# A change to a kernel

A Trainium2 kernel in raw Bass. Each change is traced through the code before it is run; then its result is given, and at the end why.

## The inputs

From the reference program:

~~~python
kernel_name = 'mk_adaln_d2_jaxref_r8_3e0628'
~~~

The reference program's inputs, by name, type and shape:

~~~text
L0_attn_x: float32 [8, 512, 128]
L0_attn_w: float32 [128]
L0_attn_u: float32 [128]
L0_attn_time_mix_k: float32 [1, 1, 128]
L0_attn_time_mix_v: float32 [1, 1, 128]
L0_attn_time_mix_r: float32 [1, 1, 128]
L0_attn_Wk: float32 [128, 128]
L0_attn_Wv: float32 [128, 128]
L0_attn_Wr: float32 [128, 128]
L0_attn_Wo: float32 [128, 128]
L0_ffn_weight: float32 [128, 128]
L0_ffn_bias: float32 [128]
L0_c: float32 [8, 128]
L0_wmod: float32 [128, 768]
L1_attn_w_cq: float32 [128, 96]
L1_attn_g_qnorm: float32 [96]
L1_attn_w_dq_nope: float32 [96, 512]
L1_attn_w_dq_rope: float32 [96, 1024]
L1_attn_w_ckv: float32 [128, 32]
L1_attn_g_kvnorm: float32 [32]
L1_attn_w_dk_nope: float32 [32, 512]
L1_attn_w_dv: float32 [32, 512]
L1_attn_w_krope: float32 [128, 64]
L1_attn_w_imp: float32 [128, 1]
L1_attn_w_selk: float32 [128, 1536]
L1_attn_w_selv: float32 [128, 512]
L1_attn_w_wink: float32 [128, 1536]
L1_attn_w_winv: float32 [128, 512]
L1_attn_w_gate: float32 [128, 3]
L1_attn_w_proj: float32 [512, 128]
L1_ffn_wf: float32 [128, 128]
L1_ffn_uf: float32 [128, 128]
L1_ffn_bf: float32 [128]
L1_ffn_wi: float32 [128, 128]
L1_ffn_ui: float32 [128, 128]
L1_ffn_bi: float32 [128]
L1_ffn_wc: float32 [128, 128]
L1_ffn_uc: float32 [128, 128]
L1_ffn_bc: float32 [128]
L1_ffn_wo: float32 [128, 128]
L1_ffn_uo: float32 [128, 128]
L1_ffn_bo: float32 [128]
L1_ffn_in_c: float32 [128]
L1_c: float32 [8, 128]
L1_wmod: float32 [128, 768]
~~~

## The kernel

This version passes the check below. Parts that the changes do not touch are left out, as marked.

~~~python
from contextlib import ExitStack
import concourse.bass as bass
import numpy as np
from concourse import mybir
ALU = mybir.AluOpType
ACT = mybir.ActivationFunctionType
F32 = mybir.dt.float32
BF16 = mybir.dt.bfloat16
FP16 = mybir.dt.float16
FP8 = mybir.dt.float8e4
AX_X = mybir.AxisListType.X
ds = bass.ds
P = 128
B, T = 8, 512
NT = T // P
HALF_B = B // 2
HEADS, NOPE, ROPE, VH = 16, 32, 64, 32
HALF = ROPE // 2
QD = NOPE + ROPE
HG = P // NOPE
# ... lines 21 to 26 stand in the diff
FP6_TO_FP8 = 1.0 / 64
WIDE = [("c", 2 * B), ("vecs", 11), ("gap", 31), ("ident", P), ("wkT", P), ("wvT", P), ("wrT", P), ("woT", P), ("ffn", P),
        ("cqkv", QL + KVL), ("kr", ROPE), ("krsw", ROPE), ("gate", 3), ("imp", 1),
        ("selk", 3 * NG * P), ("selv", HEADS * VH), ("wink", 3 * NG * P), ("winv", HEADS * VH), ("proj", NG * P),
        ("wfT", P), ("ufT", P), ("wiT", P), ("uiT", P), ("wcT", P), ("ucT", P), ("wo2T", P), ("uoT", P),
        ("cos", T), ("sin", T), ("mask", T), ("iota", KEEP)]
# ... lines 33 to 38 left out
DQ_N = 3 * NG * P
KV_N = 2 * HEADS * VH
LAT_N = DQ_N + 1
# ... lines 42 to 55 stand in the diff
RU = GU // GR
T_LAG, D_LAG = 2, 2
PV_TALL, PV_LOW = 10, 14
# ... lines 59 to 79 stand in the diff
        out += [(at, name, q + 1) for at, name in zip(proj, PROJ)]
    out += [(at, name, 0) for at, name in extra]
    return sorted((q * GU + at, name, k) for at, name, k in out)
SLOTS = {(3, "mid"): "cqkv", (3, "end"): "kr", (4, "end"): "nqT",
         (5, "mid"): "x1q", (5, "out"): "x2q", (5, "end"): "nq",
         (6, "mid"): "vw", (6, "out"): "x1k", (6, "end"): "rank",
         (7, "top"): "sel", (7, "next"): "ks", (7, "out"): "x2k", (7, "end"): "nk3",
         (8, "top"): "nk1", (8, "mid"): "vl", (8, "out"): "gates"}
START = [(n, name, 0) for n, name in enumerate(SLOTS.values())]
FIRST = group_tasks(0, 0, first=True)
# ... lines 90 to 95 left out
class Turn:
    def __init__(self, tasks, i=0):
        self.tasks, self.i = tasks, i
        self.index = {(name, k): n for n, (_, name, k) in enumerate(tasks)}
        before = [] if tasks is START else START if tasks is FIRST else START + FIRST
        loops = tasks is FULL or tasks is LAST
        self.filled0 = len(before) + loops * i * len(FULL)
# ... lines 103 to 105 left out
        self.units = units(self.groups)
        self.p0 = i * NG + 1 if loops else 0
        self.u0 = i * (NG * GU) + GU if loops else 0
# ... lines 109 to 111 left out
        self.nb = i + 1 if loops else 0
        self.first, self.last = tasks is FIRST, tasks is LAST
# ... lines 114 to 116 left out
    def filled(self, name, k=0):
        return self.filled0 + (self.index[name, k] + 1)
    def read(self, name, k=0):
        n = self.index[name, k]
        who = READER.get(name, "act")
        return (self.act0 if who == "act" else self.dve0) + readers(self.tasks[:n + 1], who)
    def at(self, step, who=None):
# ... lines 124 to 127 left out
    def g(self, k):
        return (self.g0 + k) % NG
# ... lines 130 to 132 left out
        at = self.c0 + r % (NG * GR) * (NT * HG)
        return slice(at, at + NT * HG)
    def score_bank(self, s):
        return (s if self.first else s + GU) % 3
    def rows(self, s, at):
        r, late = divmod(s - at, RU)
# ... lines 139 to 147 left out
class Steps:
    def __init__(self, eng, sem):
        self.eng, self.sem, self.base, self.n, self.total = eng, sem, 0, 0, 0
    def loop(self, i, per_turn):
        self.base, self.n, self.per = self.total + i * per_turn, 0, per_turn
    def end_loop(self, turns):
        assert self.n == self.per, f"{self.sem}: {self.n} steps in a turn, not {self.per}"
# ... lines 155 to 163 left out
    def settle(self, n=None):
        self.eng.wait_ge(self.sem, self.base + (self.n if n is None else n))
def build(nc, wide_d, mods_d, lat_d, x_d, out_d):
    with ExitStack() as ctx:
        def sb(name, shape, dt=F32):
            return ctx.enter_context(nc.sbuf_tensor(name, shape, dt))
        def sem(name):
            return ctx.enter_context(nc.semaphore(name))
        bank = [ctx.enter_context(nc.psum_tensor(f"bank{n}", [P, 512], F32)) for n in range(8)]
        W = sb("W", [P, WIDE_N])
        def w(name, lo=0, n=None):
            at, size = WIDE_AT[name]
            return W[:, at + lo:at + lo + (size - lo if n is None else n)]
# ... lines 177 to 179 left out
        X = sb("X", [P, B * T])
# ... lines 181 to 185 left out
        gates = sb("gates", [P, B, 3])
# ... lines 187 to 210 left out
        cv = Carve()
        hTc = cv(T)
        latT = cv(T)
# ... lines 214 to 221 stand in the diff
        gi = cv(T)
        c_st = cv(T)
        own = cv.at
# ... lines 225 to 230 left out
        hA = cv(T + 16)[:, 0:T + 2]
        pp = cv(T + 16)[:, 0:T + 2]
        aa = cv(T + 16)[:, 0:T + 2]
# ... lines 234 to 240 stand in the diff
        z = cv(NT, P)
        ev = cv(T)
        num = cv(T)
# ... lines 244 to 253 left out
        xd = cv(NT, P)
        xdT = cv(T)
        q8 = cv(P).bitcast(FP8)
# ... lines 257 to 263 stand in the diff
        Pb = cv(4, T)
        PT = [cv(HG, 7 * P), cv(HG, 3 * P)]
        p2 = cv(T)
        p2T = w("wkT", 0, 4 * P)
# ... lines 268 to 280 left out
        cv = Carve()
        cv.at = own
# ... lines 283 to 378 left out
        s_kr = sem("shared_key_rotated")
        s_rope = sem("rotated_ready")
        s_ksd = sem("selected_keys_ready")
        s_krA = sem("shared_key_moved_even")
        s_krB = sem("shared_key_moved_odd")
        s_ksm = sem("selected_keys_moved")
        s_lq = sem("rotated_queries_moved")
        s_lx = sem("rotated_keys_moved")
        s_ln = sem("q_and_latent_parts_moved")
# ... lines 388 to 390 left out
        s_max = sem("row_max_ready")
        s_p = sem("probs_ready")
# ... lines 393 to 400 left out
        s_nrm = sem("row_normed")
        s_comb = sem("group_combined")
# ... lines 403 to 413 stand in the diff
        s_tga = sem("last_gates_read")
        s_op = sem("out_in_psum")
# ... lines 416 to 420 left out
        def turned(turn, k):
            _, h, _, tiles = turn.units[k]
# ... lines 423 to 425 left out
        def turned_bank(turn, k):
            tiles = turn.units[k][3]
# ... lines 428 to 431 left out
        def _(sp):
            c_at = WIDE_AT["ident"][0] + P
            sp.dma_start(W[:, 0:c_at], wide_d[:, 0:c_at]).then_inc(s_mods, 16)
            sp.dma_start(wmod, mods_d.rearrange("p (l n) -> p l n", l=2)).then_inc(s_mods, 16)
            mid = WIDE_AT["cqkv"][0]
            sp.dma_start(W[:, c_at:mid], wide_d[:, c_at:mid]).then_inc(s_wide, 16)
            xv = x_d.rearrange("b (j p) c -> p b j c", p=P)
            for b in range(B):
                sp.dma_start(X[:, b * T:(b + 1) * T].rearrange("p (j c) -> p j c", c=P), xv[:, b]).then_inc(s_x if b else s_x0, 16)
            sp.dma_start(W[:, mid:], wide_d[:, mid:]).then_inc(s_late, 16)
            sp.dma_start(LW[:], lat_d).then_inc(s_late, 16)
            def lay(stage, dst, part, moved):
                for j in range(HG):
                    sp.dma_start(dst[part * NOPE:(part + 1) * NOPE, j, :],
                                 stage[j * NOPE:(j + 1) * NOPE, :]).then_inc(moved, 16)
            def lay_queries(turn, k):
                par, p = turn.g(k) % 2, turn.p0 + k
                sp.wait_ge(s_rope, p * 2 + 1)
                lay(stX1, Qb[par], 1, s_lq)
                lay(stX2, Qb[par], 2, s_lq)
# ... lines 452 to 458 stand in the diff
            def lay_keys(turn, k):
                par, p = turn.g(k) % 2, turn.p0 + k
                sp.wait_ge(s_rope, p * 2 + 2)
                lay(stX1, Kb[1][par], 1, s_lx)
                lay(stX2, Kb[1][par], 2, s_lx)
                sp.wait_ge(s_ga, turn.read("nk3", k))
# ... lines 465 to 471 stand in the diff
                    lay_shared_odd(shared)
                lay_latent_queries(turn, k)
                lay_keys(turn, k)
                lay_latent_keys(turn, k)
            def lay_selected():
                for part in range(3):
                    for j in range(HG):
                        sp.dma_start(KS[part * NOPE:(part + 1) * NOPE, :, j, :],
                                     ksp[j * NOPE:(j + 1) * NOPE, part]).then_inc(s_ksm, 16)
# ... lines 481 to 487 stand in the diff
            lay_latent_queries(start, 0)
            sp.wait_ge(s_ksd, 1)
            lay_selected()
# ... lines 491 to 504 stand in the diff
            lay_group(turn, 2)
            o_v = out_d.rearrange("b (j p) c -> p b j c", p=P)
            for b in range(B):
                sp.wait_ge(s_ob, b + 1)
                sp.dma_start(o_v[:, b], ob[:, b]).then_inc(s_st, 16)
            sp.wait_ge(s_st, 16 * B)
        @block.gpsimd
        def _(pool):
# ... lines 513 to 525 left out
            def deviation(b, n, seen, moments, used, made):
# ... lines 527 to 534 left out
                pool.tensor_tensor(moves[:, n], nmean, devs[:, n], ALU.mult).then_inc(made, 1)
                pool.wait_ge(made, b + 1)
# ... lines 537 to 552 left out
            def modulate_ffn(b):
                pool.wait_ge(s_n2, b + 1)
                step(pool.tensor_tensor(h2, h2, modrow[:, b % 2:b % 2 + 1, 2].to_broadcast([P, NT, P]), ALU.mult))
                step.settle()
# ... lines 557 to 564 stand in the diff
                if kind == "k":
                    pool.wait_ge(s_lq, p * (16 * 2 * HG) + 16 * 2 * HG)
                elif turn.tasks is not START:
# ... lines 568 to 587 stand in the diff
                step(pool.tensor_tensor(rr, ss, epsc[:, 1:3], ALU.add))
                step.settle()
                pool.tensor_tensor(rr, rr, mhalf.rearrange("p (a j) -> p a j", a=2), ALU.pow).then_inc(s_rr, 1)
            def gate_proj(b):
                for g in range(NG):
                    gate_row = garow1[:, ds(b, 1)].rearrange("p a c -> p (a c)")
                    made = pool.tensor_tensor(projg[:, g], w("proj", g * P, P), gate_row, ALU.mult)
                made.then_inc(s_projg, 1)
            ones_hv = one[:].rearrange("p (h v) -> p h v", h=1).to_broadcast([P, NT * HG, VH])
            def repeat(turn, r):
# ... lines 598 to 601 left out
                elif not turn.first:
                    pool.wait_ge(s_comb, turn.p0 + q)
                row = inv[:, r % 2].rearrange("p (n o) -> p n o", o=1).to_broadcast([P, NT * HG, VH])
                pool.tensor_tensor(ivX.rearrange("p (n v) -> p n v", v=VH), row, ones_hv, ALU.mult).then_inc(s_ix, 1)
# ... lines 606 to 645 left out
            rope(turn, "q", 1)
            rope(turn, "k", 1)
# ... lines 648 to 654 stand in the diff
                rope(turn, "k", 1)
                repeat(turn, 0)
# ... lines 657 to 660 left out
                pool.wait_ge(s_g, turn.filled("vw", 2))
# ... lines 662 to 673 left out
                pool.wait_ge(s_g, turn.filled("op", NG - 2))
# ... lines 675 to 688 left out
        def _(act):
            A = act.activation
            act.wait_ge(s_mods, 32)
            A(silt, w("c"), ACT.Tanh, scale=0.5).then_inc(s_tc, 1)
            act.wait_ge(s_wide, 16)
            A(nwn, vec("w"), ACT.Exp).then_inc(s_ew, 1)
            def row_read(b):
# ... lines 696 to 698 left out
                A(modrow[:, b % 2].rearrange("p a c -> p (a c)"), bank[4][:], ACT.Copy).then_inc(s_rowsa, 1)
            def output_gates(n):
                act.wait_ge(s_gt, n + 1)
                A(garow1[:, n * HALF_B:(n + 1) * HALF_B].rearrange("p b c -> p (b c)"), bank[7][:], ACT.Copy).then_inc(s_gproj, 1)
# ... lines 703 to 713 left out
            def mix_input(b):
# ... lines 715 to 717 left out
                A(hA[:, 1:T + 1], bank[0][:], ACT.Identity, bias=modc[:, 0, b:b + 1], scale=modc[:, 1, b:b + 1]).then_inc(s_h, 1)
            def receptance(b):
# ... lines 720 to 722 left out
                A(tr, bank[3][:], ACT.Tanh, scale=0.5).then_inc(s_tr, 1)
            def exponentials(b):
# ... lines 725 to 730 left out
                A(ex[:, 3], qd, ACT.Relu, bias=nwn).then_inc(s_arg, 1)
                act.wait_ge(s_arg, b + 1)
                A(ex[:, 0:2], ex[:, 0:2], ACT.Exp, scale=-1.0)
                A(ex[:, 2:4], ex[:, 2:4], ACT.Exp, scale=-1.0).then_inc(s_exp, 1)
# ... lines 735 to 739 left out
            def ffn_input(b):
# ... lines 741 to 743 left out
                A(xdT, bank[0][:], ACT.Copy).then_inc(s_xdTr, 1)
# ... lines 745 to 756 left out
            def read(turn, name, k):
                act.wait_ge(s_g, turn.filled(name, k))
                G, p, g = bank[7], turn.p0 + k, turn.g(k)
# ... lines 760 to 772 stand in the diff
                elif name == "nk3":
                    positive(s_lk, p * (16 * HG))
                    last = A(stM, G[:], ACT.Copy)
                elif name in ("vw", "vl"):
                    positive(s_pv, (p - 1) * (2 * GR))
                    last = A(V[int(name == "vw")][g % 2].rearrange("p t c -> p (t c)"), G[:], ACT.Copy)
                elif name == "sel":
                    last = A(sel4, G[:, 0:KEEP], ACT.Identity,
                             bias=modc[:, 6, ds(turn.nb, 1)], scale=modc[:, 7, ds(turn.nb, 1)])
                elif name == "cqkv":
                    if not turn.tasks is START:
                        act.wait_ge(s_c, turn.nb)
# ... lines 785 to 791 left out
                elif name == "z3T":
                    last = A(HT[:, (B - 1) * T:], G[:], ACT.Identity, bias=modc[:, 6, B - 1:B],
                             scale=modc[:, 7, B - 1:B], accum_out=hsum[:, B - 1:B])
                    last.then_inc(s_ga, 1)
                    act.wait_ge(s_ga, turn.read("z3T"))
                    act.sem_inc(s_h3, 1)
                    return
                elif name == "vs":
# ... lines 800 to 822 stand in the diff
                        read(turn, *task)
                    if turn.first and s == 5:
                        normed_attention(B - 1)
                    if turn.first and s in (2, 16):
                        half = s // 16
                        mine = gates[:, half * HALF_B:(half + 1) * HALF_B]
                        act.wait_ge(s_gs, half + 1)
                        A(mine, mine, ACT.Exp, scale=1.0 / T).then_inc(s_ge, 1)
                    k = s - T_LAG
                    if turn.n0 <= k < n_units and MOVER[turn.units[k][3][0]] == "act":
                        act.wait_ge(s_pT, u0 + (k + 1))
                        positive(s_pv, turn.half_free(k))
# ... lines 835 to 854 stand in the diff
                            at_p += n
                        done.then_inc(s_p, 1)
                    r, late, known = turn.rows(s, MOVE)
                    if known and late == 0:
# ... lines 859 to 869 stand in the diff
                if name and READER.get(name, "act") == "act":
                    read(start, name, 0)
            act.wait_ge(s_setup, 1)
            row_read(0)
            for b in range(-2, B + 1):
# ... lines 875 to 891 left out
                if 0 <= b + 1 < B:
                    exponentials(b + 1)
# ... lines 894 to 902 stand in the diff
            for name in TAIL:
                if READER.get(name, "act") == "act":
                    read(turn, name, 0)
            for n, (gate, bias, scale) in enumerate(((gf, hbf, 0.5), (gi, hbi, 0.5), (gg, vec("bc"), 1.0))):
                act.wait_ge(s_tg, n + 1)
                A(gate, bank[n][:], ACT.Tanh, bias=bias, scale=scale).then_inc(s_tga, 1)
            for b in range(B):
# ... lines 910 to 912 left out
                A(ho[:, b % 4], bank[out_bank[b]][:], ACT.Tanh, bias=vec("bo")).then_inc(s_ho, 1)
        @block.vector
        def _(v):
            step = Steps(v, s_dve)
            TS, TT, STT, CP = v.tensor_scalar, v.tensor_tensor, v.scalar_tensor_tensor, v.tensor_copy
# ... lines 918 to 936 left out
            def quantise(b, src):
                nb = NT * P // MXB
# ... lines 939 to 951 left out
                TT(codes, blocks, mxi_(nb, 1).to_broadcast([P, nb, MXB]), ALU.mult, saturate=False).then_inc(s_codes, 1)
            def quantise_weight():
                wT, nb = w("ffn"), P // MXB
# ... lines 955 to 1032 left out
            def maxima(b):
# ... lines 1034 to 1038 left out
                TT(qd, bank[1][:], pp[:, 0:T], ALU.subtract).then_inc(s_qd, 1)
            def wkv(b):
# ... lines 1041 to 1062 left out
                STT(rw, tr, 1.0, num, ALU.add, ALU.mult).then_inc(s_rw, 1)
# ... lines 1064 to 1105 left out
            def tokens(b, j):
                return TS(zc[:, j], X[:, ds(b * T + j * P, P)], stat1[:, ds(b * NT + j, 1), 0],
                          stat1[:, ds(b * NT + j, 1), 1], ALU.subtract, ALU.mult)
            def pick(b, j):
                return TS(onehot[:, j], w("iota"), rankT[:, j, ds(b, 1)], None, ALU.is_equal)
            def read(turn, name, k):
                v.wait_ge(s_g, turn.filled(name, k))
                G = bank[7]
                if name == "o2":
# ... lines 1115 to 1120 stand in the diff
                    v.wait_ge(s_gd, turn.read("score"))
                elif name == "gates":
                    mine = gates[:, turn.first * HALF_B:(turn.first + 1) * HALF_B]
                    CP(mine, G[:, 0:3 * HALF_B].rearrange("p (n b) -> p b n", b=HALF_B)).then_inc(s_gd, 1)
                    v.wait_ge(s_gd, turn.read("gates"))
                    step(v.tensor_reduce(gmx, mine, AX_X, ALU.max))
                    step.settle()
                    TT(mine, mine, gmx.rearrange("p (b o) -> p b o", o=1).to_broadcast([P, HALF_B, 3]), ALU.subtract).then_inc(s_gs, 1)
                elif name == "rank":
                    half = turn.first * HALF_B
                    ranks = G[:].rearrange("p (j b r) -> p j b r", j=NT, r=NOPE)[:, :, :, 0]
                    CP(rankT[:, :, half:half + HALF_B], ranks).then_inc(s_gd, 1)
                    v.wait_ge(s_gd, turn.read("rank"))
                elif name == "op":
                    TT(X[:, ds(turn.b * T, T)], X[:, ds(turn.b * T, T)], G[:], ALU.add).then_inc(s_gd, 1)
                else:
                    kp = G[:, 0:3 * NG * KEEP].rearrange("p (a g k) -> p a g k", a=3, g=NG)
                    cosk = w("cos", 0, KEEP).rearrange("p (o k) -> p o k", o=1).to_broadcast([P, NG, KEEP])
                    sink = w("sin", 0, KEEP).rearrange("p (o k) -> p o k", o=1).to_broadcast([P, NG, KEEP])
                    step(TT(ksp[:, 1], kp[:, 1], cosk, ALU.mult))
                    step(TT(kst, kp[:, 2], sink, ALU.mult))
                    step.settle()
                    step(TT(ksp[:, 1], ksp[:, 1], kst, ALU.subtract))
                    step.settle()
                    step(TT(ksp[:, 2], kp[:, 1], sink, ALU.mult))
                    step(TT(kst, kp[:, 2], cosk, ALU.mult))
                    CP(ksp[:, 0], kp[:, 0]).then_inc(s_gd, 1)
                    step.settle()
                    TT(ksp[:, 2], ksp[:, 2], kst, ALU.add).then_inc(s_ksd, 1)
            def normed_out(b):
                v.wait_ge(s_rstd, b + 1)
                v.wait_ge(s_ksm, (b + 1 if isinstance(b, int) else b + 2) * (16 * 3 * HG))
                for j in range(NT):
                    made = TS(z4[:, j], X[:, ds(b * T + j * P, P)], mv[:, j, 0:1], rstd[:, j:j + 1], ALU.subtract, ALU.mult)
                made.then_inc(s_z4, 1)
# ... lines 1156 to 1163 left out
            def cell_new(before):
                step.settle(before)
                TS(c_st, gf, 0.5, None, ALU.mult).then_inc(s_c, 1)
            def attend(turn):
                n_units, u0, r0, p0 = len(turn.units), turn.u0, turn.r0, turn.p0
                mark = {}
                def gate_of(q, a):
# ... lines 1171 to 1177 stand in the diff
                def selected_sums(q):
                    v.wait_ge(s_p2, p0 + (q + 1))
                    mark["l2"] = step(v.tensor_reduce(l2, p2v, AX_X, ALU.add))
                def selected_inverse():
                    step.settle(mark["l2"])
                    mark["l2"] = step(v.reciprocal(l2, l2))
                def selected_normed(q):
# ... lines 1185 to 1190 stand in the diff
                    if not (turn.first and r < 2):
                        v.wait_ge(s_ix, r0 + (r - 1))
                    step(v.reciprocal(inv[:, r % 2], lsum[:, turn.row_cols(r)]))
                    step.settle()
                    TS(inv[:, r % 2], inv[:, r % 2], gate_of(q, 2 * a), None, ALU.mult).then_inc(s_inv, 1)
                def row_normed(r):
# ... lines 1197 to 1199 left out
                    if a == 0 and not turn.first:
                        v.wait_ge(s_g, turn.filled("op", q - 1))
                    TT(wcT if a else ocT, bank[5][:], ivT, ALU.mult).then_inc(s_nrm, 1)
                def row_added(r):
                    q, a = divmod(r, GR)
                    if a == 1:
                        v.wait_ge(s_nrm, r0 + (r + 1))
                        TT(ocT, ocT, wcT, ALU.add).then_inc(s_comb, 1)
                        v.wait_ge(s_comb, p0 + (q + 1))
                for s in range(turn.n1):
                    task = turn.at(s - 1, "dve")
                    if task:
                        read(turn, *task)
                    if s < n_units:
                        _, _, a, tiles = turn.units[s]
                        v.wait_ge(s_qk, u0 + (s + 1))
                        if not (turn.first and s < 4):
# ... lines 1217 to 1226 stand in the diff
                    k = s - D_LAG
                    if turn.n0 <= k < n_units and MOVER[turn.units[k][3][0]] == "dve":
                        v.wait_ge(s_pT, u0 + (k + 1))
# ... lines 1230 to 1233 left out
                    for at, row_part in ((INVERT, row_inverted), (NORM, row_normed), (ADD, row_added)):
                        r, late, known = turn.rows(s, at)
# ... lines 1236 to 1239 left out
                    if turn.first:
# ... lines 1241 to 1250 left out
                            gates_normed(1)
                            top_counted()
                        if s == 19:
# ... lines 1254 to 1267 stand in the diff
                        if at == 13:
                            v.wait_ge(s_c, turn.nb)
                        tokens(turn.nb, at - 13)
                    if g == 2 and at == 17:
                        for j in range(NT):
                            last = pick(turn.nb, j)
# ... lines 1274 to 1276 left out
                    if g == 0 and not turn.first:
                        if at == 0:
                            step(CP(gtc[:, 1], gates[:, ds(turn.nb, 1)].rearrange("p b n -> p (b n)")))
                        if at == 9:
                            v.wait_ge(s_gd, turn.read("op", q - 1))
# ... lines 1282 to 1337 left out
            def gates_normed(half):
# ... lines 1339 to 1345 left out
                if half == 0:
                    step.settle()
                    step(CP(gtc[:, 1], gates[:, 0]))
            attend(Turn(FIRST))
# ... lines 1350 to 1356 stand in the diff
            step.end_loop(B - 1)
            step(CP(gtc[:, 0], gates[:, B - 1]))
            turn = Turn(LAST, B - 1)
            attend(turn)
            read(turn, "op", NG - 2)
            v.wait_ge(s_gd, turn.read("op", NG - 2))
# ... lines 1363 to 1368 left out
            v.wait_ge(s_c, B + 1)
# ... lines 1370 to 1374 left out
            def out_added(b):
                v.wait_ge(s_oT, b + 1)
                TT(ob[:, b].rearrange("p j c -> p (j c)"), X[:, b * T:(b + 1) * T], bank[out_bank[b]][:], ALU.add).then_inc(s_ob, 1)
# ... lines 1378 to 1383 left out
        def _(pe):
            MM = pe.matmul
            ident = w("ident")
# ... lines 1387 to 1416 left out
            def project_mixes(b):
                pe.wait_ge(s_h, b + 1)
                for n, (name, s_out, s_free) in enumerate((("wkT", s_k, s_qd), ("wvT", s_v, s_vr), ("wrT", s_r, s_tr))):
# ... lines 1420 to 1422 left out
                    MM(bank[1 + n][:], wpast[:, n], hA[:, 0:T], start=False, stop=True).then_inc(s_out, 1)
# ... lines 1424 to 1450 left out
            def score(dst, b):
# ... lines 1452 to 1462 left out
            def fill(turn, name, k):
                n = turn.index[name, k]
                if n > 0:
                    _, before, kb = turn.tasks[n - 1]
                    pe.wait_ge(s_gd if READER.get(before) else s_ga, turn.read(before, kb))
                elif turn.tasks is not START:
                    pe.wait_ge(s_ga, turn.act0)
                    pe.wait_ge(s_gd, turn.dve0)
# ... lines 1471 to 1474 left out
                elif name == "rank":
                    pe.wait_ge(s_rank, 2 if turn.first else 1)
# ... lines 1477 to 1490 left out
                elif name == "sel":
                    pe.wait_ge(s_zc, turn.nb + 1)
# ... lines 1493 to 1497 left out
                elif name == "cqkv":
                    pe.wait_ge(s_hTc, turn.nb + 1)
                    for j in range(NT):
                        last = MM(G[:, j * P:(j + 1) * P], hTc[:, j * P:(j + 1) * P], w("cqkv"), start=True, stop=True)
                elif name == "nqT":
                    pe.wait_ge(s_nq, turn.nb + 1)
                    last = turn4(G, lat)
                elif name == "vs":
                    for j in range(HG):
                        mine = w("selv").rearrange("p (g j v) -> p g j v", g=NG, j=HG)[:, :, j]
                        last = MM(G[j * KEEP:(j + 1) * KEEP, 0:NG * VH].rearrange("p (g v) -> p g v", g=NG), sel4, mine,
                                  start=True, stop=True)
                elif name == "vw":
                    for t in range(NT):
                        last = MM(G[:, t * P:(t + 1) * P], hTc[:, t * P:(t + 1) * P], w("winv", g * P, P),
                                  start=True, stop=True)
                elif name == "vl":
# ... lines 1515 to 1525 stand in the diff
                    if g == 0:
                        pe.wait_ge(s_projg, turn.b + 1)
                    for t in range(NT):
                        last = MM(G[:, t * P:(t + 1) * P], ocT[:, (NT - 1 - t) * P:(NT - t) * P], projg[:, g],
                                  start=True, stop=True)
                elif name == "z4T":
                    pe.wait_ge(s_z4, turn.b + 1)
                    last = turn4(G, z4)
                elif name in ("gf", "gi", "gc"):
                    pe.wait_ge(s_c, turn.b + 1)
# ... lines 1536 to 1539 left out
                last.then_inc(s_g, 1)
            turn4 = turn
            def attend(turn):
                n_units, u0, p0 = len(turn.units), turn.u0, turn.p0
                def values(r, low, c):
                    q, a = divmod(r, GR)
                    if c == 0:
                        if low == 0:
                            done = turn.r0 + r
                            if not (isinstance(done, int) and done == 0):
                                pe.wait_ge(s_nrm, done)
                            else:
                                pe.wait_ge(s_scr, 1)
                            if a == 0:
                                pe.wait_ge(s_ga, turn.read("vl", q) if ("vl", q) in turn.index else turn.act0)
# ... lines 1555 to 1565 left out
                def spread(r):
                    pe.wait_ge(s_ix, turn.r0 + (r + 1))
                    done = turn.r0 + r
                    if not (isinstance(done, int) and done == 0):
                        pe.wait_ge(s_iv, done)
                    for n in range(NT):
                        last = pe.transpose(bank[6][:, n * P:(n + 1) * P], ivX[:, n * P:(n + 1) * P], ident)
                    last.then_inc(s_sp, 1)
                for s in range(turn.n1):
                    if s < n_units:
                        q, h, a, tiles = turn.units[s]
                        g = turn.g(q)
# ... lines 1578 to 1584 stand in the diff
                                pe.wait_ge(s_krB, turn.b * (16 * HG) + 16 * HG)
                        if s % GU == RU:
                            pe.wait_ge(s_lx, (p0 + q) * (16 * 2 * HG) + 16 * 2 * HG)
# ... lines 1588 to 1605 stand in the diff
                        if known and c < parts:
                            values(r, low, c)
                    r, late, known = turn.rows(s, SPREAD)
                    if known and late == 0:
                        spread(r)
                    k = s - T_LAG
                    if turn.n0 <= k < n_units:
                        tiles = turn.units[k][3]
                        pe.wait_ge(s_p, u0 + (k + 1))
                        if not (turn.first and k < 2):
                            before = turn.units[(k - 2) % GU][3][0]
# ... lines 1617 to 1633 left out
            for b in range(-2, B + 1):
# ... lines 1635 to 1649 left out
                if 0 <= b - 2 < HALF_B:
                    score(bank[5], b - 2).then_inc(s_sc, 1)
                if 0 <= b < B - 1:
                    rows(b + 1)
                if -1 <= b < 1:
# ... lines 1655 to 1661 stand in the diff
            def gate_past(n, name):
                MM(bank[n][:], w(f"u{name}T"), c_st, start=True, stop=False)
            def gate_now(n, name):
                MM(bank[n][:], w(f"w{name}T"), HT[:, (B - 1) * T:], start=False, stop=True).then_inc(s_tg, 1)
            def out_first(b):
                MM(bank[out_bank[b]][:], w("wo2T"), HT[:, b * T:(b + 1) * T], start=True, stop=False)
            def out_cell(b):
                MM(bank[out_bank[b]][:], w("uoT"), c_st, start=False, stop=True).then_inc(s_op, 1)
# ... lines 1670 to 1675 left out
            pe.wait_ge(s_p, all_units)
            pe.wait_ge(s_c, B)
# ... lines 1678 to 1688 left out
            pe.wait_ge(s_ga, last_turn.read("z4T"))
# ... lines 1690 to 1695 left out
            pe.wait_ge(s_c, B + 1)
# ... lines 1697 to 1702 left out
def _wide(d):
# ... lines 1704 to 1711 left out
    cos = np.tile(np.cos(angle).T, (HG, 1)).astype(np.float32)
    sin = np.tile(np.sin(angle).T, (HG, 1)).astype(np.float32)
# ... lines 1714 to 1750 left out
~~~

## The check

Each version is built for the chip and then run in the instruction-level simulator with its race detector on. The run must end, and the outputs must be finite and agree with the reference within bounds. A version can fail by a data race, a semaphore race, a deadlock, NaN or inf, wrong values, a read of memory that it has not written, or a refusal by the build. The simulator fills memory that was never written with NaN and refuses most reads of bytes that still belong to an earlier tile.

## Change 1, to the kernel above

~~~diff
--- before.py
+++ after.py
@@ -21,6 +21,7 @@
 NG = HEADS // HG
 QL, KVL = 96, 32
 KEEP = 32
+RT_PAD = 6
 MXB = 32
 LN_EPS, RMS_EPS = 1e-5, 1e-6
 MASKED = -1e30
@@ -42,14 +43,11 @@
 STEPS = ((3,), (2,)), ((1, 0),)
 def units(groups):
     return [(q, h, a, tiles) for q in range(groups) for a in range(2) for half in STEPS for h in range(HG) for tiles in half]
-def scores_at(a, t):
-    return KEEP if a == 0 and t < NT - 1 else 0
-def laid(a, tiles):
+def laid(tiles):
     at, out = 0, []
     for t in reversed(tiles):
-        lo = scores_at(a, t)
-        out.append((t, (t + 1) * P, lo, at))
-        at += lo + (t + 1) * P + (lo if t == 0 else 0)
+        out.append((t, (t + 1) * P, at))
+        at += (t + 1) * P
     return out[::-1]
 GU = len(units(1))
 GR = 2
@@ -59,21 +57,21 @@
 INVERT, SPREAD, MOVE, NORM, ADD = 12, 14, 15, 16, 17
 MOVER = {3: "dve", 2: "act", 1: "dve"}
 PROJ = ["x1q", "x2q", "nq", "x1k", "x2k", "nk3", "nk1", "vw", "vl"]
-READER = {"op": "dve", "ks": "dve", "o2": "dve", "rank": "dve", "score": "dve", "gates": "dve"}
+READER = {"op": "dve", "s2": "dve", "ks": "dve", "o2": "dve", "rank": "dve", "score": "dve", "gates": "dve"}
 def group_tasks(q, g, last=False, first=False):
-    steps, proj, extra = {"op": 8, "p2T": 18, "o2": 20}, (0, 2, 4, 6, 7, 9, 11, 13, 15), []
+    steps, proj, extra = {"op": 8, "s2": 10, "o2": 20}, (0, 1, 3, 6, 7, 5, 11, 13, 15), []
     if g == 0:
-        steps, proj = {"op": 7, "p2T": 18, "o2": 20}, (0, 1, 3, 5, 6, 9, 10, 21, 22)
+        steps, proj = {"op": 7, "s2": 10, "o2": 20}, (0, 1, 3, 6, 8, 5, 9, 21, 22)
         extra = [(7, "z3T"), (11, "score"), (12, "vs"), (13, "gates"), (21, "rank")] if first else [(12, "z4T"), (14, "gf"), (15, "gi"), (19, "gc")]
     if first:
-        proj = (0, 1, 3, 5, 6, 9, 10, 14, 16)
+        proj = (0, 1, 3, 6, 8, 5, 9, 14, 16)
     if g == 2 and not last:
-        proj = (0, 1, 3, 5, 6, 9, 10, 11, 12)
+        steps["s2"], proj = 9, (0, 1, 3, 6, 7, 5, 10, 11, 12)
         extra = [(15, "cqkv"), (17, "kr"), (19, "sel"), (21, "ks"), (22, "nqT")]
     if g == 3 and not last:
-        proj = (1, 2, 4, 6, 7, 10, 11, 13, 15)
+        proj = (1, 2, 4, 6, 7, 5, 11, 13, 15)
         extra = [(22, "vs")]
-    out = [(steps["p2T"], "p2T", q), (steps["o2"], "o2", q)]
+    out = [(steps["s2"], "s2", q), (steps["o2"], "o2", q)]
     if not first:
         out += [(steps["op"], "op", q - 1)]
     if not (last and g == NG - 1):
@@ -214,8 +212,9 @@
         lat = cv(NT, P)
         zc = cv(NT, P)
         stX1, stX2, stN, stM = cv(T), cv(T), cv(T), cv(T)
-        rt = cv(4, T)
-        Qb, Kb, V = [cv(HG, T)], [[cv(HG, KEEP + T)], [cv(HG, T)]], [[cv(NT, HG * VH)], [cv(NT, HG * VH)]]
+        rt = [cv(T), cv(T + RT_PAD)[:, RT_PAD:], cv(T + 32 - RT_PAD)[:, 0:T], cv(T + RT_PAD)[:, RT_PAD:]]
+        cv(32 - RT_PAD)
+        Qb, Kb, V = [cv(HG, T)], [[cv(HG, T)], [cv(HG, T)]], [[cv(NT, HG * VH)], [cv(NT, HG * VH)]]
         vsbd = cv(NG, HG, VH)
         KS = cv(NG, HG, KEEP)
         sel4 = cv(KEEP)
@@ -234,7 +233,7 @@
         bb = cv(T + 16)[:, 0:T + 2]
         qd = cv(T)
         ex = cv(4, T)
-        late = own + 3 * HG * T + HG * KEEP + NT * P
+        late = own + 3 * HG * T + NT * P
         assert cv.at <= late
         cv.at = late
         z3 = cv(NT, P)
@@ -257,7 +256,7 @@
         cv = Carve()
         cv.at = own
         Qb.append(cv(HG, T))
-        Kb[0].append(cv(HG, KEEP + T))
+        Kb[0].append(cv(HG, T))
         Kb[1].append(cv(HG, T))
         V[0].append(cv(NT, HG * VH))
         V[1].append(cv(NT, HG * VH))
@@ -403,11 +402,10 @@
         s_g = sem("shared_bank_filled")
         s_ga = sem("shared_bank_read_by_act")
         s_gd = sem("shared_bank_read_by_dve")
-        s_ksc = sem("selected_keys_in_group_buffer")
-        s_s2 = sem("selected_scores_ready")
         s_s2m = sem("selected_scores_shifted")
         s_p2 = sem("selected_probs_ready")
         s_p2n = sem("selected_probs_normed")
+        s_p2t = sem("selected_probs_turned")
         s_z4 = sem("z4_ready")
         s_c = sem("cell_ready")
         s_tg = sem("last_gates_in_psum")
@@ -452,7 +450,7 @@
             def lay_shared_odd(b):
                 sp.wait_ge(s_krA, b * (16 * HG) + 16 * HG)
                 for j in range(HG):
-                    sp.dma_start(Kb[0][1][NOPE:QD, j, KEEP:], Kb[0][0][NOPE:QD, j, KEEP:]).then_inc(s_krB, 16)
+                    sp.dma_start(Kb[0][1][NOPE:QD, j], Kb[0][0][NOPE:QD, j]).then_inc(s_krB, 16)
             def lay_latent_queries(turn, k):
                 sp.wait_ge(s_ga, turn.read("nq", k))
                 lay(stN, Qb[turn.g(k) % 2], 0, s_ln)
@@ -465,7 +463,7 @@
                 lay(stM, Kb[1][par], 0, s_lk)
             def lay_latent_keys(turn, k):
                 sp.wait_ge(s_ga, turn.read("nk1", k))
-                lay(stN, Kb[0][turn.g(k) % 2][:, :, KEEP:], 0, s_ln)
+                lay(stN, Kb[0][turn.g(k) % 2], 0, s_ln)
             def lay_group(turn, k, shared=None):
                 lay_queries(turn, k)
                 if shared is not None:
@@ -481,7 +479,7 @@
             def lay_shared(b):
                 sp.wait_ge(s_kr, b + 1)
                 for j in range(HG):
-                    sp.dma_start(Kb[0][0][NOPE:QD, j, KEEP:], stX1[0:ROPE]).then_inc(s_krA, 16)
+                    sp.dma_start(Kb[0][0][NOPE:QD, j], stX1[0:ROPE]).then_inc(s_krA, 16)
             lay_shared(0)
             start = Turn(START)
             lay_queries(start, 0)
@@ -491,14 +489,18 @@
             lay_latent_keys(start, 0)
             lay_keys(start, 0)
             lay_group(Turn(FIRST), 1, shared=0)
-            with sp.Fori(0, B - 1) as i:
+            for i in range(B - 1):
                 turn = Turn(FULL, i)
                 lay_group(turn, 1)
                 lay_group(turn, 2)
+                lay_shared(i + 1)
+                lay_queries(turn, 3)
+                lay_latent_queries(turn, 3)
                 sp.wait_ge(s_ksd, i + 2)
+                sp.wait_ge(s_g, turn.filled("s2", 2))
                 lay_selected()
-                lay_shared(i + 1)
-                lay_group(turn, 3)
+                lay_keys(turn, 3)
+                lay_latent_keys(turn, 3)
                 lay_group(turn, 4, shared=i + 1)
             turn = Turn(LAST, B - 1)
             lay_group(turn, 1)
@@ -557,8 +559,8 @@
                 pool.tensor_tensor(h2, h2, modrow[:, b % 2:b % 2 + 1, 1].to_broadcast([P, NT, P]), ALU.add).then_inc(s_h2m, 1)
             def rope(turn, kind, k):
                 pool.wait_ge(s_ga, turn.read("x2" + kind, k))
-                step(pool.tensor_tensor(rt[:, 2], rt[:, 0], w("cos"), ALU.mult))
-                step(pool.tensor_tensor(rt[:, 3], rt[:, 1], w("sin"), ALU.mult))
+                step(pool.tensor_tensor(rt[2], rt[0], w("cos"), ALU.mult))
+                step(pool.tensor_tensor(rt[3], rt[1], w("sin"), ALU.mult))
                 step.settle()
                 p = turn.p0 + k
                 use = p * 2 + (0 if kind == "q" else 1)
@@ -568,20 +570,20 @@
                     pool.wait_ge(s_lx, p * (16 * 2 * HG))
                 if turn.g(k) == 0 and kind == "q":
                     pool.wait_ge(s_krA, turn.nb * (16 * HG) + 16 * HG)
-                step(pool.tensor_tensor(stX1, rt[:, 2], rt[:, 3], ALU.subtract))
-                step(pool.tensor_tensor(rt[:, 0], rt[:, 0], w("sin"), ALU.mult))
-                step(pool.tensor_tensor(rt[:, 1], rt[:, 1], w("cos"), ALU.mult))
-                step.settle()
-                pool.tensor_tensor(stX2, rt[:, 0], rt[:, 1], ALU.add).then_inc(s_rope, 1)
+                step(pool.tensor_tensor(stX1, rt[2], rt[3], ALU.subtract))
+                step(pool.tensor_tensor(rt[0], rt[0], w("sin"), ALU.mult))
+                step(pool.tensor_tensor(rt[1], rt[1], w("cos"), ALU.mult))
+                step.settle()
+                pool.tensor_tensor(stX2, rt[0], rt[1], ALU.add).then_inc(s_rope, 1)
                 pool.wait_ge(s_rope, use + 1)
             def shared_key(turn, moved):
                 pool.wait_ge(s_ga, turn.read("kr"))
-                step(pool.tensor_tensor(rt[0:ROPE, 2], rt[0:ROPE, 0], w("cos")[0:ROPE], ALU.mult))
-                step(pool.tensor_tensor(rt[0:ROPE, 3], rt[0:ROPE, 1], w("sin")[0:ROPE], ALU.mult))
+                step(pool.tensor_tensor(rt[2][0:ROPE], rt[0][0:ROPE], w("cos")[0:ROPE], ALU.mult))
+                step(pool.tensor_tensor(rt[3][0:ROPE], rt[1][0:ROPE], w("sin")[0:ROPE], ALU.mult))
                 step.settle()
                 if moved is not None:
                     pool.wait_ge(s_lx, moved * (16 * 2 * HG))
-                pool.tensor_tensor(stX1[0:ROPE], rt[0:ROPE, 2], rt[0:ROPE, 3], ALU.add).then_inc(s_kr, 1)
+                pool.tensor_tensor(stX1[0:ROPE], rt[2][0:ROPE], rt[3][0:ROPE], ALU.add).then_inc(s_kr, 1)
                 pool.wait_ge(s_kr, turn.nb + 1)
             def rms(turn):
                 pool.wait_ge(s_ga, turn.read("cqkv"))
@@ -648,7 +650,7 @@
             repeat(turn, 0)
             repeat(turn, 1)
             step.end_part()
-            with pool.Fori(0, B - 1) as i:
+            for i in range(B - 1):
                 step.loop(i, STEPS_POOL_C)
                 turn = Turn(FULL, i)
                 rope(turn, "q", 1)
@@ -760,13 +762,13 @@
                 if name == "kr":
                     if not turn.tasks is START:
                         act.wait_ge(s_rope, (turn.p0 + 3) * 2)
-                    A(rt[0:ROPE, 0], G[0:ROPE], ACT.Copy)
-                    last = A(rt[0:ROPE, 1], G[ROPE:P], ACT.Copy)
+                    A(rt[0][0:ROPE], G[0:ROPE], ACT.Copy)
+                    last = A(rt[1][0:ROPE], G[ROPE:P], ACT.Copy)
                 elif name[0] == "x":
                     positive(s_rope, p * 2 + (name[2] == "k"))
                     if name == "x1q" and g == 0:
                         act.wait_ge(s_kr, turn.nb + 1)
-                    last = A(rt[:, int(name[1]) - 1], G[:], ACT.Copy)
+                    last = A(rt[int(name[1]) - 1], G[:], ACT.Copy)
                 elif name in ("nq", "nk1"):
                     positive(s_ln, (p * 2 + (name == "nk1")) * (16 * HG))
                     last = A(stN, G[:], ACT.Copy)
@@ -800,23 +802,17 @@
                     for j in range(HG):
                         q = slice(j * KEEP, (j + 1) * KEEP)
                         last = A(vsbd[q, :, j], G[q, 0:NG * VH].rearrange("p (g v) -> p g v", g=NG), ACT.Copy)
-                elif name == "p2T":
-                    last = A(p2T, G[:], ACT.Copy)
                 elif name == "z4T":
                     last = A(HT[:, ds(turn.b * T, T)], G[:], ACT.Identity, bias=modc[:, 9, ds(turn.b, 1)],
                              scale=modc[:, 10, ds(turn.b, 1)])
                 else:
                     act.wait_ge(s_c, turn.b + 1)
+                    act.wait_ge(s_p2t, turn.p0 + NG)
                     gate, bias, scale = {"gf": (gf, hbf, 0.5), "gi": (gi, hbi, 0.5), "gc": (gg, vec("bc"), 1.0)}[name]
                     last = A(gate, G[:], ACT.Tanh, bias=bias, scale=scale)
                 last.then_inc(s_ga, 1)
-            def selected_keys(turn, k):
-                if turn.g(k) == 0:
-                    act.wait_ge(s_ksm, turn.nb * (16 * 3 * HG) + 16 * 3 * HG)
-                A(Kb[0][turn.g(k) % 2][0:QD, :, 0:KEEP], KS[0:QD, turn.g(k)], ACT.Copy).then_inc(s_ksc, 1)
             def attend(turn):
                 n_units, u0 = len(turn.units), turn.u0
-                p2h = p2.rearrange("p (t j k) -> p j t k", t=NT, j=HG)
                 for s in range(turn.n1):
                     task = turn.at(s - 1, "act")
                     if task:
@@ -835,20 +831,9 @@
                         A(turned(turn, k), turned_bank(turn, k), ACT.Copy).then_inc(s_pa, 1)
                     if s < n_units:
                         q, h, a, tiles = turn.units[s]
-                        B_ = bank[turn.score_bank(s)]
                         act.wait_ge(s_max, u0 + (s + 1))
-                        if turn.g(q) == 1 and s % GU == 1:
-                            act.wait_ge(s_c, turn.b + 1)
-                        done, at_p = None, 0
-                        for t, n, lo, at in laid(a, tiles):
-                            if lo:
-                                picked = slice(0, NT, NT - 1) if t == 0 else slice(t, t + 1)
-                                m = 2 if t == 0 else 1
-                                scores = B_[:, at:at + m * (KEEP + P)].rearrange("p (m x) -> p m x", m=m)[:, :, 0:KEEP]
-                                made = A(p2h[:, h, picked], scores, ACT.Copy)
-                                if h == HG - 1 and t == 0:
-                                    made.then_inc(s_s2, 1)
-                        for t, n, lo, at in laid(a, tiles):
+                        at_p = 0
+                        for t, n, _ in laid(tiles):
                             c = turn.col(s, t)
                             here = Pb[:, s % 4, at_p:at_p + n]
                             done = A(here, here, ACT.Exp, bias=nmax[:, c:c + 1], scale=-1.0, accum_out=lsum[:, c:c + 1])
@@ -859,11 +844,9 @@
                         act.wait_ge(s_sp, turn.r0 + (r + 1))
                         positive(s_nrm, turn.r0 + r)
                         A(ivT, bank[6][:], ACT.Copy).then_inc(s_iv, 1)
-                    if s < n_units and s % GU == 14:
+                    if s < n_units and s % GU == 13:
                         act.wait_ge(s_s2m, turn.p0 + (s // GU + 1))
                         A(p2, p2, ACT.Exp).then_inc(s_p2, 1)
-                    if s < n_units and s % GU == 18 and ("nq", s // GU + 1) in turn.index:
-                        selected_keys(turn, s // GU + 1)
             start = Turn(START)
             def slot(b, where):
                 name = SLOTS.get((b, where))
@@ -894,9 +877,8 @@
                 slot(b, "out")
                 if 0 <= b < B:
                     normed_ffn(b)
-            selected_keys(start, 0)
             attend(Turn(FIRST))
-            with act.Fori(0, B - 1) as i:
+            for i in range(B - 1):
                 attend(Turn(FULL, i))
             turn = Turn(LAST, B - 1)
             attend(turn)
@@ -1115,6 +1097,8 @@
                     v.wait_ge(s_nrm, (turn.p0 + k) * GR + 1)
                     TT(ocT, ocT, G[:], ALU.add).then_inc(s_gd, 1)
                     v.wait_ge(s_gd, turn.read("o2", k))
+                elif name == "s2":
+                    v.transpose(p2, G[:]).then_inc(s_gd, 1)
                 elif name == "score":
                     step(CP(top, G[:]))
                     CP(marked, G[:]).then_inc(s_gd, 1)
@@ -1171,7 +1155,7 @@
                     return gtc[:, int(turn.first or q == NG - 1), a:a + 1]
                 p2v = p2.rearrange("p (n k) -> p n k", k=KEEP)
                 def selected_shifted(q):
-                    v.wait_ge(s_s2, p0 + (q + 1))
+                    v.wait_ge(s_gd, turn.read("s2", q))
                     step(v.tensor_reduce(nm2, p2v, AX_X, ALU.max, negate=True))
                     step.settle()
                     TT(p2v, p2v, nm2.rearrange("p (n o) -> p n o", o=1).to_broadcast([P, 16, KEEP]), ALU.add).then_inc(s_s2m, 1)
@@ -1185,6 +1169,15 @@
                     step.settle(mark["l2"])
                     STT(p2v, p2v, gate_of(q, 1), l2.rearrange("p (n o) -> p n o", o=1).to_broadcast([P, 16, KEEP]),
                         ALU.mult, ALU.mult).then_inc(s_p2n, 1)
+                def selected_turned(q):
+                    v.wait_ge(s_p2n, p0 + (q + 1))
+                    if q > 0:
+                        v.wait_ge(s_g, turn.filled("o2", q - 1))
+                    elif not turn.first:
+                        v.wait_ge(s_g, turn.filled0)
+                    for t in range(NT):
+                        last = v.transpose(p2T[:, (NT - 1 - t) * P:(NT - t) * P], p2[:, t * P:(t + 1) * P])
+                    last.then_inc(s_p2t, 1)
                 def row_inverted(r):
                     q, a = divmod(r, GR)
                     v.wait_ge(s_p, u0 + RU * (r + 1))
@@ -1217,10 +1210,10 @@
                             v.wait_ge(s_pT, u0 + (s - 3))
                         v.sem_inc(s_seen, 1)
                         at_p = 0
-                        for t, n, lo, at in laid(a, tiles):
+                        for t, n, at in laid(tiles):
                             c = turn.col(s, t)
                             last = v.tensor_tensor_reduce(Pb[:, s % 4, at_p:at_p + n],
-                                                          bank[turn.score_bank(s)][:, at + lo:at + lo + n],
+                                                          bank[turn.score_bank(s)][:, at:at + n],
                                                           w("mask", T - n), -1.0, 3e38, ALU.add, ALU.min, nmax[:, c:c + 1])
                             at_p += n
                         last.then_inc(s_max, 1)
@@ -1254,14 +1247,16 @@
                             top_ranked()
                     q, at = divmod(s, GU)
                     g = turn.g(q)
-                    if at == 13:
+                    if at == 12:
                         selected_shifted(q)
+                    if at == 14:
+                        selected_sums(q)
                     if at == 15:
-                        selected_sums(q)
+                        selected_inverse()
                     if at == 16:
-                        selected_inverse()
+                        selected_normed(q)
                     if at == 17:
-                        selected_normed(q)
+                        selected_turned(q)
                     if turn.last:
                         continue
                     if g == 2 and 13 <= at < 13 + NT:
@@ -1350,7 +1345,7 @@
             TS(c_st, vec("in_c").to_broadcast([P, T]), 1.0, None, ALU.mult).then_inc(s_c, 1)
             step.settle()
             step.end_part()
-            with v.Fori(0, B - 1) as i:
+            for i in range(B - 1):
                 step.loop(i, STEPS_C)
                 step(CP(gtc[:, 0], gates[:, ds(i, 1)].rearrange("p b n -> p (b n)")))
                 attend(Turn(FULL, i))
@@ -1515,11 +1510,13 @@
                     for t in range(NT):
                         last = MM(G[:, t * P:(t + 1) * P], latT[QL:P, t * P:(t + 1) * P],
                                   LW[QL:P, HEADS * VH + g * P:HEADS * VH + (g + 1) * P], start=True, stop=True)
-                elif name == "p2T":
-                    pe.wait_ge(s_p2n, p + 1)
-                    for t in range(NT):
-                        last = pe.transpose(G[:, (NT - 1 - t) * P:(NT - t) * P], p2[:, t * P:(t + 1) * P], ident)
+                elif name == "s2":
+                    if g == 0:
+                        pe.wait_ge(s_ksm, turn.nb * (16 * 3 * HG) + 16 * 3 * HG)
+                    for j in range(HG):
+                        last = MM(G[j * KEEP:(j + 1) * KEEP], KS[0:QD, g, j], Qb[g % 2][0:QD, j], start=True, stop=True)
                 elif name == "o2":
+                    pe.wait_ge(s_p2t, p + 1)
                     last = MM(G[:], vsbd[:, g].rearrange("p j v -> p (j v)"), p2T, start=True, stop=True)
                 elif name == "op":
                     pe.wait_ge(s_comb, p + 1)
@@ -1578,7 +1575,6 @@
                         if s % GU == 0:
                             pe.wait_ge(s_lq, (p0 + q) * (16 * 2 * HG) + 16 * 2 * HG)
                             pe.wait_ge(s_ln, (p0 + q) * (16 * 2 * HG) + 16 * 2 * HG)
-                            pe.wait_ge(s_ksc, p0 + (q + 1))
                             if g == 0:
                                 pe.wait_ge(s_krA, turn.nb * (16 * HG) + 16 * HG)
                             if g == 1:
@@ -1588,18 +1584,11 @@
                             pe.wait_ge(s_lk, (p0 + q) * (16 * HG) + 16 * HG)
                         if s >= 3 or not turn.first:
                             before = s - 2 if s < 2 else s - 3
-                            _, _, a3, tiles3 = turn.units[before]
-                            pe.wait_ge(s_p if scores_at(a3, tiles3[0]) else s_max, u0 + (before + 1))
+                            pe.wait_ge(s_max, u0 + (before + 1))
                         B_ = bank[turn.score_bank(s)]
                         query = lambda t: Qb[g % 2][0:QD, h, t * P:(t + 1) * P]
-                        for t, n, lo, at in laid(a, tiles):
-                            skip = 0 if lo or a else KEEP
-                            last = MM(B_[:, at:at + lo + n], query(t), Kb[a][g % 2][0:QD, h, skip:skip + lo + n],
-                                      start=True, stop=True)
-                            if lo and t == 0:
-                                at += lo + n
-                                last = MM(B_[:, at:at + KEEP], query(NT - 1), Kb[0][g % 2][0:QD, h, 0:KEEP],
-                                          start=True, stop=True)
+                        for t, n, at in laid(tiles):
+                            last = MM(B_[:, at:at + n], query(t), Kb[a][g % 2][0:QD, h, 0:n], start=True, stop=True)
                         last.then_inc(s_qk, 1)
                     for low, at, parts in ((0, PV_TALL, 4), (1, PV_LOW, 2)):
                         r, c, known = turn.rows(s, at)
@@ -1655,7 +1644,7 @@
                     output_gates(b + 1)
                 slot(b, "end")
             attend(Turn(FIRST))
-            with pe.Fori(0, B - 1) as i:
+            for i in range(B - 1):
                 attend(Turn(FULL, i))
             last_turn = Turn(LAST, B - 1)
             attend(last_turn)
~~~

### Trace

1. Hunks in order.
- `RT_PAD`; `laid(tiles)` loses the selected-key columns; `scores_at` is gone.
- Task table: `p2T` at 18 is replaced by `s2` at 10 (9 for g 2), read by the vector engine; projection steps move.
- `rt` becomes four separate tiles, three of them padded; `Kb[0]` shrinks by KEEP per head; `late` shrinks with it.
- Semaphores: `s_ksc`, `s_s2` removed, `s_p2t` added.
- SP: `Kb[0]` slices, `range` for `Fori`, selected-key move later, behind `filled("s2", 2)`.
- Pool: `rt` indexing, `range`.
- ACT: `p2T`, `selected_keys` and score copies removed; the gf/gi/gc branch gains `act.wait_ge(s_p2t, turn.p0 + NG)`; the p2 Exp moves from 14 to 13; `range`.
- Vector: `s2` read transposes bank 7 into `p2`; `selected_turned` writes `p2T`; selected steps at 12, 14, 15, 16, 17; `range`.
- PE: `s2` fill, `s_p2t` wait before `o2`, plain score loop, `s_max` only.

2. Space: `rt` takes T + (T+6) + (T+26) + (T+6) + 26 = 4T+64 elements, 64 more than before. The first `Kb[0]` loses HG*KEEP = 128, so the total shrinks. `late = own + 3*HG*T + NT*P` drops the same 128 as the second `Kb[0]`. This closes.

3. Is the new layout right? `s2` writes G[32j+k, query] from `KS[0:QD, g, j]` and `Qb[g % 2][0:QD, j]`: K = 96, output starting at partition 32j, 512 fp32, one bank. The Trainium skill's VectorE page says its transpose works on independent 32x32 blocks. So `v.transpose(p2, G[:])` gives p2[32j+a, 32c+k] = score of head j, query 32c+a, key k. `p2v` groups 32 keys, so max and sum run over one head's keys. The second transpose gives p2T[32j+k, query], with tiles reversed by `NT - 1 - t` as before. `vsbd` has rows j*KEEP+k. This closes. DVE reads PSUM legally, and the data is fp32.

4. Are the `s2` operands written? `KS` is laid by SP; for g = 0 PE waits `s_ksm` at nb+1 batches. In FIRST, nb = 0 and `lay_selected()` ran in the start part. Queries are covered by `s_lq` and `s_ln` at s%GU == 0, nine or ten steps earlier. For the next batch SP waits `filled("s2", 2)`, which is q = 2, g = 3, the last reader of the old `KS`. This closes.

5. Is `p2T` free when overwritten? `selected_turned` waits for `filled("o2", q - 1)`, or `filled0` at q = 0 of a loop turn, which covers every earlier fill. In FIRST the weights under `p2T` were last used by PE work preceding the `s2` fill in its queue, and `woT` by GpSimd work that PE had waited for by then. This closes. p2 order in FIRST: read at s = 11, shift at 12, Exp by ACT at 13, sums at 14, inverse 15, normed 16, turned 17, PE `o2` at 20. No cycle there.

6. Now the new ACT wait. Unit counts: STEPS gives 8 + 4 units per a, so GU = 24 and RU = 12. `s_p2t` rises once per group. FIRST gives 1, and FULL turn i has p0 = 4i+1 with groups q = 0..3, g = 1, 2, 3, 0 (`gate_of` uses `q == NG - 1` for the next batch's g = 0). For i = 0, p0 = 1: counts are 2, 3, 4 after q = 0, 1, 2 and 5 after q = 3. The new wait asks for p0 + NG = 5, hence for q = 3's own `selected_turned`, called at `at == 17`, s = 3*24+17 = 89.

7. When does ACT meet it? For g = 0 not first, `extra = [(12, "z4T"), (14, "gf"), (15, "gi"), (19, "gc")]`. So gf is task step 72+14 = 86, gi 87, gc 91. ACT takes `turn.at(s - 1, "act")` at the head of iteration s, so it reads gf at s = 87 and stops until `s_p2t` is 5. The body of `at` is left out; the call and the table put gf two vector iterations before 89.

8. Can the vector engine get to s = 89 without ACT's iteration 87?
- p2's Exp for q = 3 was issued at s = 85: already done.
- Score buffer at s = 89: `s_pT` at u0+86, unit 85, whose Exp ACT issued at s = 85: available.
- Move at s = 89: k = 87, position 15, tiles (2,), an ACT move, so no vector wait. At s = 88, k = 86 is tile 3, and unit 86's Exp was issued at s = 86: available.
- Row parts: NORM = 16, 88 - 16 = 72 = 6*12, so `row_normed(6)` runs at s = 88. It multiplies `bank[5]` by `ivT`. Row 6's `ivT` comes from ACT at MOVE = 15: 87 - 15 = 72, so s = 87, by `A(ivT, bank[6][:], ACT.Copy).then_inc(s_iv, 1)`, which stands after `read` in the same ACT iteration.
The waits inside `row_normed` are left out, but its data dependency on that `ivT` is plain. ACT's queue is strict FIFO, so the copy cannot pass the blocked read.

9. Is there a second closure, not resting on hidden lines of `row_normed`? PE fills gi next after gf: `fill` does `pe.wait_ge(s_gd if READER.get(before) else s_ga, turn.read(before, kb))`, with before = gf. `s_ga` is incremented only by ACT's `last.then_inc(s_ga, 1)` after the blocked wait. PE thus stops at task step 87, and cannot issue units 88 and 89. The vector engine at s = 89 needs `v.wait_ge(s_qk, u0 + (s + 1))`, unit 89. So the cycle is ACT gf -> `s_p2t` 5 -> vector s = 89 -> `s_qk` for unit 89 -> PE past gi -> `s_ga` of gf -> ACT. The place of the fill call is left out, but its step is 87, and step 8 gives a cycle in any case.

10. Could the count be met by something else? `s_p2t` has one increment, `last.then_inc(s_p2t, 1)`, once per group. There is no spare count, so 5 is not reachable early.

11. Remaining places. Replacing `Fori` by `range` makes i an int, so `normed_out` now takes `b + 1 if isinstance(b, int)` where the loop used b + 2: a weaker wait for the next batch's selected-key move. What `z4` shares storage with, and the step of the call, are left out, so this is only a possible race. It lies in the same stretch of q = 3, and the vector's `s2` read at s = 83 also stands behind `s_ksm` through PE. SP's later key move is fed by `s2` at step 58 and feeds units of q = 3, so no cycle there.

12. Weighing: layout, space and `KS` reuse close. The gate wait asks for an event two steps ahead that depends on ACT's own later copy and on PE passing ACT's release. This holds on every schedule in the first FULL turn. The weakened `normed_out` wait is only possible. The forecast is a deadlock at the read of gf.

Verdict before the run: it deadlocks (chance of passing: 7 in 100).

### Result

The version deadlocked.

~~~text
DeadlockException: Deadlock detected!
simulate(): machine quiescent with 6 timeline(s) still parked — deadlock:
  Core 0: DVE waits for PE, PE waits for ACT, ACT waits for DVE.
  Core 0: DVE is stuck at I-8766 (EventSemaphore, just before kernel.py:1215): scores_ready (Sem172) is 112 and must be >= 113. PE I-16436 (Matmult, kernel.py:1591) would add 1, but comes 3 instructions after I-16432, where PE is stuck; 655 more instructions would add to it.
  Core 0: PE is stuck at I-16432 (EventSemaphore, just before kernel.py:1533): shared_bank_read_by_act (Sem187) is 64 and must be >= 65. ACT I-3662 (Activation, kernel.py:812) would add 1, but ACT is stuck at it; 293 more instructions would add to it.
  Core 0: ACT is stuck at I-3662 (Activation, kernel.py:812): selected_probs_turned (Sem192) is 4 and must be >= 5. DVE I-8786 (StreamTranspose, kernel.py:1179) would add 1, but comes 15 instructions after I-8766, where DVE is stuck; 27 more instructions would add to it.
  Core 0: PL is stuck at I-1852 (EventSemaphore, just before kernel.py:607): row_sums_inverted (Sem180) is 9 and must be >= 10. DVE I-8850 (TensorScalarPtr, kernel.py:1188) would add 1, but comes 65 instructions after I-8766, where DVE is stuck; 54 more instructions would add to it.
  Core 0: SP is stuck at I-311 (DMACopy, kernel.py:443): rotated_ready (Sem163) is 12 and must be >= 13. PL I-1863 (TensorTensor, kernel.py:577) would add 1, but comes 8 instructions after I-1852, where PL is stuck; 51 more instructions would add to it.
~~~

## Trying a fix

Steps 6 and 9 found it: ACT at gf wants `s_p2t` 5 and has 4; PE lacks `s_ga` 65 before gi; DVE stops at s = 88, a step sooner, since 24 + 89 = 113. At most gc needs the wait, as `gg` likely shares `p2`. Step 11's weakened `s_ksm` wait is mended too.

~~~diff
--- before.py
+++ after.py
@@ -808,5 +808,6 @@
                 else:
                     act.wait_ge(s_c, turn.b + 1)
-                    act.wait_ge(s_p2t, turn.p0 + NG)
+                    if name == "gc":
+                        act.wait_ge(s_p2t, turn.p0 + NG)
                     gate, bias, scale = {"gf": (gf, hbf, 0.5), "gi": (gi, hbi, 0.5), "gc": (gg, vec("bc"), 1.0)}[name]
                     last = A(gate, G[:], ACT.Tanh, bias=bias, scale=scale)
@@ -1134,5 +1135,5 @@
             def normed_out(b):
                 v.wait_ge(s_rstd, b + 1)
-                v.wait_ge(s_ksm, (b + 1 if isinstance(b, int) else b + 2) * (16 * 3 * HG))
+                v.wait_ge(s_ksm, min(b + 2, B) * (16 * 3 * HG))
                 for j in range(NT):
                     made = TS(z4[:, j], X[:, ds(b * T + j * P, P)], mv[:, j, 0:1], rstd[:, j:j + 1], ALU.subtract, ALU.mult)
~~~

ACT meets gc at s = 92, after the vector engine turns p2 at s = 89, so the cycle opens. The earlier kernel wrote `gf` and `gi` at s = 87 and 88 while `p2` was live, so neither can share it. The `s_ksm` count is again b + 2 in the loop and B at the end; SP reaches it from step 58 on. The risk is a later fault in left-out code, such as a race over the shared tiles. Chance of passing: 77 in 100.

The patched version passed the check.

The run confirms that the cycle is gone; the patched version was not run on a chip. The patch cures the fault and keeps the whole change. That `gg` shares `p2` is a guess at left-out lines. The need of the restored `s_ksm` count is not proven; it may add order that `s2` for g = 0 already gives through PE.

## Why change 1 failed

The rule comes from the code: an in-order ACT must not wait for an event that its own later release of bank 7 feeds. Before the change no such wait was needed. PE filled `p2T` from `p2` at task step 90, ACT read it at s = 91, and only then came gc at s = 92. A chip would hang too: the Trainium skill's page on debugging hangs lists unsatisfiable semaphore waits as a cause, and ACT's queue is strict FIFO.

The trace in hindsight. The forecast was right, and steps 6, 7 and 9 decided it. Step 9's cycle is real, but its link "vector s = 89 -> `s_qk` for unit 89" was not the one that bound: DVE stopped at unit 88, which step 9 also says PE cannot issue. Step 8 is false in one place: it calls the move of unit 86 at s = 88 available because its Exp was issued, but PE turns unit 86 in its own step 88 (`k = s - T_LAG`), after the scores of unit 88 and so behind the blocked gi fill. The `row_normed(6)` chain of step 8 was not reached, because the score wait of step 88 comes before it. Steps 7, 8 and 9 leaned on left-out lines, among them the bodies of `at` and `rows` and the fill call; the message confirms the fill order. Step 11's weakened `normed_out` wait is no race in this kernel: the vector engine's `s2` read at s = 83 already stands behind `s_ksm` through PE; the patched version restores the count all the same.

To carry over. When a wait is added to one reader of a shared PSUM bank, compare the step that gives its count with the steps at which the bank's next fills need that reader's release. Put the wait only on the read whose destination needs it, and see that the awaited event can come without that read's release or any later work of the waiting engine. If it cannot, move the task or the event.
